# A change to a kernel

A Trainium2 kernel in raw Bass. Each change is traced through the code before it is run; then its result is given, and at the end why.

## The inputs

The reference program's inputs, by name, type and shape:

~~~text
L0_attn_x: float32 [2, 2048, 256]
L0_attn_w_qkv: float32 [768, 256]
L0_attn_b_qkv: float32 [768]
L0_attn_w_o: float32 [256, 256]
L0_attn_b_o: float32 [256]
L0_ffn_W_Q: float32 [256, 256]
L0_ffn_W_K: float32 [256, 256]
L0_ffn_W_O: float32 [256, 256]
L0_ffn_W_inv: float32 [256, 256]
L0_ffn_V_fwd: float32 [8, 256, 64]
L0_ffn_W_fwd: float32 [8, 256, 64]
L0_ffn_U_fwd: float32 [8, 256, 64]
L0_ffn_b_fwd: float32 [8, 256]
L0_ffn_V_inv: float32 [8, 256, 64]
L0_ffn_W_inv_exp: float32 [8, 256, 64]
L0_ffn_U_inv: float32 [8, 256, 64]
L0_ffn_b_inv: float32 [8, 256]
L0_ffn_router_w1: float32 [256, 256]
L0_ffn_router_b1: float32 [256]
L0_ffn_router_w2: float32 [8, 256]
L0_ffn_router_b2: float32 [8]
L0_ffn_alpha_bi: float32 []
L0_ffn_expert_bias: float32 [8]
L1_attn_w_qkv: float32 [256, 768]
L1_attn_b_qkv: float32 [768]
L1_attn_w_out: float32 [256, 256]
L1_attn_b_out: float32 [256]
L1_ffn_weight: float32 [256, 256]
L1_ffn_gate_w: float32 [8, 256]
L1_ffn_lora_U: float32 [8, 16, 256]
L1_ffn_lora_V: float32 [8, 256, 16]
~~~

## The kernel

This version passes the check below. Parts that the changes do not touch are left out, as marked.

~~~python
from contextlib import ExitStack
import concourse.bass as bass
from concourse import mybir
F32 = mybir.dt.float32
F32R = mybir.dt.float32r
BF16 = mybir.dt.bfloat16
I32 = mybir.dt.int32
ALU = mybir.AluOpType
ACT = mybir.ActivationFunctionType
AX = mybir.AxisListType
P = 128
B, T, D, H = 2, 2048, 256, 16
C = D // H
# ... lines 14 to 17 left out
KT = T // P
E, R = 8, 64
KR = E * R
E1, R1 = 8, 16
G = 4
NG = B * H // G
VW = 32
REACH = 64
WIN = P + 2 * REACH
# ... lines 27 to 40 left out
def f32(ap):
    return ap.bitcast(F32)
def split_matmul(nc, out, stationary, moving, n_k, start, stop):
    last = None
    passes = [(k, s, m) for k in range(n_k) for s, m in ((0, 0), (0, 1), (1, 0))]
    for n, (k, s, m) in enumerate(passes):
# ... lines 47 to 49 left out
class Names:
# ... lines 51 to 62 left out
    def sem(self, name):
        sem = self.nc.alloc_semaphore(name=f"{self.tag}_{name}")
        self.sems.append(sem)
        return sem
def phase_weights(nc, W, I):
    with ExitStack() as ctx:
# ... lines 69 to 72 left out
        raw_qkv = n.sb("raw_qkv", [P, 2, DK, 3 * D])
        raw_o = n.sb("raw_o", [P, 2, DK, D])
        raw_g = n.sb("raw_g", [P, DK, E1 + E1 * R1 + D])
        raw_v = n.sb("raw_v", [P, 1, D])
        pos = n.sb("pos", [P, KT], I32)
        posf = n.sb("posf", [P, KT])
        lb = n.sb("lb", [64, 2])
        bank = n.ps("bank", 8 * CH)
# ... lines 81 to 83 left out
        high = n.sem("high")
        low = n.sem("low")
        step = n.sem("step")
        loads = [(square["WQ"][:], I["W_Q"], DK), (square["WK"][:], I["W_K"], DK),
# ... lines 88 to 93 left out
                 (raw_qkv[:, 0], I["w_qkvT_0"], DK), (raw_qkv[:, 1], I["w_qkv_1"], DK),
                 (raw_o[:, 0], I["w_oT_0"], DK), (raw_o[:, 1], I["w_out_1"], DK),
                 (raw_g[:, :, 0:E1], I["gateT"], DK),
                 (raw_g[:, :, E1:E1 + E1 * R1], I["lora_UT"], DK),
                 (raw_g[:, :, E1 + E1 * R1:], I["weightT"], DK),
                 (raw_v[:], I["lora_V"], 1),
                 (W["w2"][:], I["router_w2T"], DK)]
        rows = [(W["bqk"][:, l, :], I["b_qkv"][l][0:2 * D].rearrange("(m p) -> p m", p=P)) for l in (0, 1)]
        rows += [(W["bv"][:, l, :], I["b_qkv"][l][2 * D:3 * D].unsqueeze(0).broadcast_to([P, D])) for l in (0, 1)]
        rows += [(W["bo"][:, l, :], I["b_o"][l].unsqueeze(0).broadcast_to([P, D])) for l in (0, 1)]
        rows += [(W["b1"][:], I["router_b1"].rearrange("(m p) -> p m", p=P))]
        rows += [(W["alpha"][:], I["alpha"].unsqueeze(0).broadcast_to([P, 1]))]
        rows += [(lb[32 * r:32 * r + E, j:j + 1], I[k].rearrange("(p o) -> p o", o=1))
                 for r in (0, 1) for j, k in enumerate(("router_b2", "expert_bias"))]
        n_loads = len(loads) + len(rows)
        WQ, WK, WIQ, WIK = (square[k] for k in ("WQ", "WK", "WIQ", "WIK"))
        block = ctx.enter_context(nc.Block())
        @block.sync
        def _(sp):
            for dst, src, k in loads:
                sp.dma_start(dst, src.rearrange("(k p) n -> p k n", p=P)).then_inc(loaded, DMA)
        @block.scalar
        def _(act):
            with nc.allow_non_contiguous_dma("biases, a few hundred bytes"):
                for dst, src in rows:
                    act.dma_start(dst, src).then_inc(loaded, DMA)
            for m, dst in ((0, WIQ), (1, WIK)):
                act.wait_ge(product, m + 1)
                nc.scalar.activation(dst[:].rearrange("p k n -> p (k n)"), bank[:, m * CH:(m + 1) * CH],
                                     ACT.Copy).then_inc(high, 1)
            for j in range(N_SPLIT):
                act.wait_ge(product, 3 + j)
                dst = split_target(W, j)
                nc.scalar.activation(dst(0), bank[:, (2 + j % 6) * CH:(3 + j % 6) * CH],
                                     ACT.Copy).then_inc(high, 1)
# ... lines 129 to 136 stand in the diff
            for m, src in ((0, WQ), (1, WK)):
                for t in range(DK):
                    for k in range(DK):
                        last = nc.tensor.matmul(bank[:, m * CH + t * D:m * CH + (t + 1) * D],
                                                square["WinvT"][:, k, t * P:(t + 1) * P], src[:, k, :],
                                                start=(k == 0), stop=(k == DK - 1), skip_group_check=True)
                last.then_inc(product, 1)
            pe.wait_ge(high, 2)
            j = 0
            for left, right in ((WQ, "Vf"), (WIQ, "Vi"), (WK, "Wf"), (WIK, "Wi")):
                for t in range(DK):
                    if j >= 6:
                        pe.wait_ge(low, j - 5)
                    for k in range(DK):
                        last = nc.tensor.matmul(bank[:, (2 + j % 6) * CH:(3 + j % 6) * CH],
                                                left[:, k, t * P:(t + 1) * P], wide[right][:, k, :],
                                                start=(k == 0), stop=(k == DK - 1))
                    last.then_inc(product, 1)
                    j += 1
            for t in range(DK):
                pe.wait_ge(low, j - 5)
                for r, left in enumerate((WQ, WIQ)):
                    for k in range(DK):
                        o = (2 + j % 6) * CH + r * D
                        last = nc.tensor.matmul(bank[:, o:o + D], left[:, k, t * P:(t + 1) * P],
                                                square["W1T"][:, k, :], start=(k == 0),
                                                stop=(k == DK - 1), skip_group_check=True)
                last.then_inc(product, 1)
                j += 1
            for half in range(4):
                u = wide["Uf" if half < 2 else "Ui"]
                pe.wait_ge(low, j - 5)
                for r in range(2):
                    m = 2 * (half % 2) + r
                    for k in range(DK):
                        o = (2 + j % 6) * CH + r * D
                        last = nc.tensor.matmul(bank[:, o:o + D], u[:, k, m * P:(m + 1) * P],
                                                square["WOT"][:, k, :], start=(k == 0),
                                                stop=(k == DK - 1), skip_group_check=True)
                last.then_inc(product, 1)
                j += 1
            for k in range(DK):
                last = nc.tensor.matmul(bank[0:2 * E, 0:D], bT[:, k, :], square["WOT"][:, k, :],
                                        start=(k == 0), stop=(k == DK - 1))
            last.then_inc(product, 1)
        @block.vector
        def _(dve):
            for j in range(N_SPLIT):
                dve.wait_ge(high, 3 + j)
# ... lines 186 to 196 stand in the diff
            for r in (0, 1):
                nc.vector.tensor_tensor(W["b2"][32 * r:32 * r + E, :], lb[32 * r:32 * r + E, 0:1],
                                        lb[32 * r:32 * r + E, 1:2], ALU.add).then_inc(step, 1)
            nc.vector.tensor_copy(W["ident_bf"][:], W["ident"][:]).then_inc(step, 1)
            dve.wait_ge(step, 1)
            nc.vector.reciprocal(W["inv_n"][:], posf[:]).then_inc(step, 1)
        @block.gpsimd
        def _(pool):
            pool.memset(W["ident"][:], 0.0).then_inc(drawn, 1)
            pool.memset(W["mask"][:], 0.0).then_inc(drawn, 1)
            pool.memset(W["ones"][:], 1.0).then_inc(drawn, 1)
            pool.memset(W["half"][:], -0.5).then_inc(drawn, 1)
            pool.iota(pos[:], [[P, KT]], base=1, channel_multiplier=1).then_inc(drawn, 1)
            pool.wait_ge(drawn, 5)
            pool.affine_select(out=W["ident"][:], in_=W["ident"][:], compare_op=ALU.not_equal, fill=1.0,
                               base=0, pattern=[[-1, P]], channel_multiplier=1).then_inc(drawn, 1)
            pool.affine_select(out=W["mask"][:], in_=W["mask"][:], compare_op=ALU.is_ge, fill=NEG,
                               base=0, pattern=[[1, WIN]], channel_multiplier=-1).then_inc(drawn, 1)
            pool.wait_ge(drawn, 7)
            pool.affine_select(out=W["mask"][:], in_=W["mask"][:], compare_op=ALU.is_ge, fill=NEG,
                               base=2 * REACH, pattern=[[-1, WIN]], channel_multiplier=1).then_inc(drawn, 1)
N_DRAWN = 8
N_SPLIT = 14
def split_target(W, j):
    if j < 8:
        name, branch, t = ("AQ" if j < 4 else "BK"), (j // 2) % 2, j % 2
        return lambda part: W[name][:, part, t, branch * KR:(branch + 1) * KR]
    if j < 10:
        return lambda part: W["RT"][:, part, j - 8, :]
# ... lines 226 to 237 stand in the diff
    NQ, NV = (2, 1) if first else (4, 2)
    with ExitStack() as ctx:
        n = Names(nc, ctx, f"p{layer}")
        stats = n.sb("stats", [P, 2, TT, 6])
        mean_var = n.sb("mean_var", [P, 2, TT, 2])
        var_eps = n.sb("var_eps", [P, 2, TT])
        rstd = n.sb("rstd", [P, 2, TT])
        xn = n.sb("xn", [P, 2, TT, D])
        xT = n.sb("xT", [P, 2, 2, DK, CH], F32R)
        cum = n.sb("cum", [P, DK, CH])
        carry = n.sb("carry", [P, 2, DK])
        cT = n.sb("cT", [P, 2, 2, DK, CH], F32R) if first else None
        parts = n.sb("parts", [P, 4, 3, CH], BF16)
        rest = n.sb("rest", [P, 2, CH])
        v_out = n.sb("v_out", [P, 2, TT, H, VW])
        gelu = n.sb("gelu", [P, 2, DK, CH]) if first else None
        logT = n.sb("logT", [64, CH]) if first else None
        ps_t = n.ps("ps_t", DK * CH)
        ps_qk = n.ps("ps_qk", NQ * CH)
        ps_v = n.ps("ps_v", NV * CH)
        ps_h = n.ps("ps_h", 2 * CH) if first else None
        ps_l = n.ps("ps_l", CH) if first else None
        x_loaded = [n.sem(f"x_loaded{u}") for u in range(2)]
        stat = n.sem("stat")
        eps_ready = n.sem("eps_ready")
        rstd_ready = n.sem("rstd_ready")
        xn_ready = n.sem("xn_ready")
# ... lines 265 to 308 left out
        def store_turned(sp, i, u):
# ... lines 310 to 312 left out
            for part in range(2):
                for k in range(DK):
                    sp.dma_start(S["xT"][u, part, k, :, tok], f32(xT[:, u, part, k, :])
                                 ).then_inc(stored[u], DMA)
            if first:
                wait_apart(sp, c_low, DK * (c + 1), passed)
                for part in range(2):
                    for k in range(DK):
                        sp.dma_start(S["cT"][u, part, k, :, tok], f32(cT[:, u, part, k, :])
# ... lines 322 to 369 left out
        def _(pool):
            def third_parts(i, u):
                for m in range(4):
                    pool.wait_ge(part2, 4 * (2 * i + u) + m + 1)
                    pool.tensor_tensor(parts[:, m, 2, :], rest[:, m % 2, :], parts[:, m, 1, :],
                                       ALU.subtract).then_inc(part3, 1)
# ... lines 376 to 389 left out
        def _(dve):
            def statistics(i, u):
# ... lines 392 to 400 left out
                nc.vector.tensor_scalar(var_eps[:, u], mean_var[:, u, :, 1], EPS, None, ALU.add
                                        ).then_inc(eps_ready, 1)
            def normalise(i, u):
                c = 2 * i + u
                dve.wait_ge(rstd_ready, c + 1)
                for t in range(TT):
                    nc.vector.tensor_scalar(xn[:, u, t], xn[:, u, t], mean_var[:, u, t, 0:1],
                                            rstd[:, u, t:t + 1], ALU.subtract, ALU.mult).then_inc(xn_ready, 1)
            def transposed(i, u):
# ... lines 410 to 414 left out
                for k in range(DK):
                    dve.wait_ge(t_high, DK * c + k + 1)
                    nc.vector.tensor_tensor(xT[:, u, 1, k, :], ps_t[:, k * CH:(k + 1) * CH],
                                            f32(xT[:, u, 0, k, :]), ALU.subtract).then_inc(t_low, 1)
                    if first:
                        nc.vector.tensor_tensor_scan(cum[:, k, :], W["ones"][:, 0:CH],
                                                     ps_t[:, k * CH:(k + 1) * CH], carry[:, u, k:k + 1],
                                                     ALU.mult, ALU.add).then_inc(cum_done, 1)
                if first:
                    dve.wait_ge(cum_done, cum_seed + DK * (c + 1))
                    nc.vector.tensor_copy(carry[:, u, :], cum[:, :, CH - 1]).then_inc(carry_done, 1)
                    for k in range(DK):
                        dve.wait_ge(c_high, DK * c + k + 1)
                        nc.vector.tensor_tensor(cT[:, u, 1, k, :], cum[:, k, :], f32(cT[:, u, 0, k, :]),
                                                ALU.subtract).then_inc(c_low, 1)
            def rests(i, u, ms):
                for m in ms:
# ... lines 432 to 434 left out
                    nc.vector.scalar_tensor_tensor(rest[:, m % 2, :], ps_qk[:, (m % NQ) * CH:(m % NQ + 1) * CH],
                                                   W["bqk"][:, layer, m:m + 1], parts[:, m, 0, :],
                                                   ALU.add, ALU.subtract).then_inc(rest_ready, 1)
            def values(i, u):
                for half in range(2):
# ... lines 440 to 442 left out
                    nc.vector.tensor_tensor(
# ... lines 444 to 447 left out
                        .broadcast_to([P, 2, H, C]), ALU.add).then_inc(v_done, 1)
# ... lines 449 to 486 left out
        def _(act):
            def turned(i, u):
                c = 2 * i + u
                act.wait_ge(stored[u], chunk_stores * (i + 1))
                for k in range(DK):
                    act.wait_ge(t_ready, c + 1)
                    nc.scalar.activation(xT[:, u, 0, k, :], ps_t[:, k * CH:(k + 1) * CH], ACT.Copy
                                         ).then_inc(t_high, 1)
                if first:
                    for k in range(DK):
                        act.wait_ge(cum_done, cum_seed + DK * c + k + 1)
                        nc.scalar.activation(cT[:, u, 0, k, :], cum[:, k, :], ACT.Copy).then_inc(c_high, 1)
            def chunk(i, u):
                c = 2 * i + u
                for m in range(4):
# ... lines 502 to 504 left out
                    nc.scalar.activation(parts[:, m, 0, :], ps_qk[:, (m % NQ) * CH:(m % NQ + 1) * CH],
                                         ACT.Identity, bias=W["bqk"][:, layer, m:m + 1]).then_inc(part1, 1)
                    act.wait_ge(rest_ready, NQ + j + 1)
                    nc.scalar.activation(parts[:, m, 1, :], rest[:, m % 2, :], ACT.Copy).then_inc(part2, 1)
            def router(i, u):
                c = 2 * i + u
                for r in range(2):
                    for m in range(DK):
                        act.wait_ge(h_ready, 4 * c + 2 * r + m + 1)
                        o = (m % 2) * CH
                        nc.scalar.activation(gelu[:, r, m, :], ps_h[:, o:o + CH], ACT.Gelu,
                                             bias=W["b1"][:, m:m + 1]).then_inc(gelu_done, 1)
                act.wait_ge(log_ready, c + 1)
                act.wait_ge(lt_ready, c + 1)
                for r in range(2):
                    last = nc.scalar.activation(logT[32 * r:32 * r + E, :], ps_l[32 * r:32 * r + E, :],
                                                ACT.Identity, bias=W["b2"][32 * r:32 * r + E, :])
                    last.then_inc(logT_done, 1)
            act.sem_inc(gelu_done, 2)
            if first:
                nc.scalar.activation(logT[:], W["ones"][0:64, 0:CH], ACT.Copy).then_inc(logT_clear, 1)
# ... lines 526 to 540 left out
        def _(pe):
# ... lines 542 to 550 left out
            def queries_keys(i, u):
                c = 2 * i + u
                pe.wait_ge(t_low, t_low_seed + DK * (c + 1))
                w = W[f"qkv{layer}"]
# ... lines 555 to 559 left out
            def values(i, u, half):
                c = 2 * i + u
                w = W[f"qkv{layer}"]
# ... lines 563 to 609 left out
def load_group(sp, K, Q, S, kq_loaded, g, par, k_cols, k_off):
    b, f0 = g // NG2, (g % NG2) * G * C
    for row, k_part, q_part in PART_ROWS:
        def rows_of(which, part, t0, n):
            return S["parts"][which, ds(b, 1), part, ds(f0, G * C), t0:t0 + n].rearrange(
                "o (h c) t -> c (o h) t", h=G)
        dst = K[row:row + C, ds(par * (G * k_cols), G * k_cols)].rearrange("c (h t) -> c h t", h=G)
        sp.dma_start(dst[:, :, k_off:k_off + T], rows_of(1, k_part, 0, T)).then_inc(kq_loaded, DMA)
        for qc in range(NCH):
            dst = Q[row:row + C, ds(par * (G * T) + qc * G * CH, G * CH)]
            sp.dma_start(dst.rearrange("c (h t) -> c h t", h=G), rows_of(0, q_part, qc * CH, CH)
# ... lines 621 to 632 left out
def phase_attend_full(nc, W, S):
    scale = 1.0 / D ** 0.5
# ... lines 635 to 642 left out
    with ExitStack() as ctx:
        n = Names(nc, ctx, "a0")
        K = n.sb("K", [NROWS, 2 * G * T], BF16)
        Q = n.sb("Q", [NROWS, 2 * G * T], BF16)
# ... lines 647 to 655 left out
        ps_s = n.ps("ps_s", 4 * CH)
# ... lines 657 to 670 left out
        exp_done = n.sem("exp_done")
# ... lines 672 to 700 left out
        def _(pool):
            def store_maxima(c):
                pool.wait_ge(m_low, c + 1)
                for part in range(2):
                    pool.dma_start(Q[ROW_M + part:ROW_M + part + 1, ds((c % (2 * NCH)) * (G * CH), G * CH)],
                                   m_parts[:, part, :]).then_inc(m_loaded, DMA)
# ... lines 707 to 722 left out
        def _(dve):
            def split_maxima(c):
# ... lines 725 to 730 left out
                nc.vector.tensor_tensor(m_parts[:, 1, :], turned, m_parts[:, 0, :], ALU.subtract
# ... lines 732 to 746 left out
            def normalise(it):
# ... lines 748 to 750 left out
                nc.vector.reciprocal(recip[:], turned[:, :, :, C]).then_inc(o_recip, 1)
                dve.wait_ge(o_recip, it + 1)
                dve.wait_ge(o_stored, DMA * (it + 1))
                nc.vector.tensor_tensor(o_out[:], turned[:, :, :, 0:C],
                                        recip[:].unsqueeze(3).broadcast_to([P, TT, G, C]), ALU.mult
# ... lines 756 to 775 left out
        def _(act):
            def iteration(it):
                for j in range(NS):
# ... lines 779 to 781 left out
                    nc.scalar.activation(prob[:, j % 4, :], ps_s[:, (j % 2) * 2 * CH:(j % 2 + 1) * 2 * CH],
                                         ACT.Exp, scale=scale).then_inc(exp_done, 1)
                act.wait_ge(pv_done, 2 + KT * (it + 1))
                act.wait_ge(o_turned, it + 1)
                nc.scalar.activation(oT[:], ps_o[:], ACT.Copy).then_inc(oT_ready, 1)
            constant_rows(act, K, Q, W, rows_set, zeros_set)
            act.sem_inc(exp_done, 2)
            nc.scalar.activation(oT[:], W["ones"][:], ACT.Copy).then_inc(oT_ready, 1)
# ... lines 790 to 792 left out
        def _(pe):
# ... lines 794 to 826 left out
            def scores(it, j):
                half = ((it // NCH) % 2) * (G * T)
                pe.wait_ge(exp_done, NS * it + j + 1)
                for r in range(2):
                    h = 2 * (j % 2) + r
                    last = nc.tensor.matmul(
                        ps_s[:, (2 * (j % 2) + r) * CH:(2 * (j % 2) + r + 1) * CH],
# ... lines 834 to 836 left out
            def add_values(it, kt):
# ... lines 838 to 841 left out
                pe.wait_ge(exp_done, 2 + NS * it + 2 * kt + 2)
# ... lines 843 to 889 left out
def phase_attend_band(nc, W, S):
    scale = 1.0 / C ** 0.5
# ... lines 892 to 897 left out
    with ExitStack() as ctx:
        n = Names(nc, ctx, "a1")
        K = n.sb("K", [NROWS, 2 * GK], BF16)
        Q = n.sb("Q", [NROWS, 2 * GQ], BF16)
# ... lines 902 to 911 left out
        ps_s = n.ps("ps_s", 4 * CH)
# ... lines 913 to 928 left out
        exp_done = n.sem("exp_done")
# ... lines 930 to 958 left out
        def _(pool):
            def store_maxima(c):
                pool.wait_ge(m_low, c + 1)
                for part in range(2):
                    pool.dma_start(Q[ROW_M + part:ROW_M + part + 1, ds((c % (2 * NCH)) * (G * CH), G * CH)],
                                   m_parts[:, part, :]).then_inc(m_loaded, DMA)
# ... lines 965 to 989 left out
        def _(dve):
            def split_maxima(c):
# ... lines 992 to 996 left out
                nc.vector.tensor_tensor(m_parts[:, 1, :], ps_m[0:G * TT, 0:P], m_parts[:, 0, :],
                                        ALU.subtract).then_inc(m_low, 1)
            def maxima(c, lo, hi):
                if lo == 0 and (not isinstance(c, int) or c > 0):
                    dve.wait_ge(nm_ready, c)
                for k in range(lo, hi):
                    if k % 2 == 0:
                        wait_apart(dve, a_ready, G * TT // 2 * c + k // 2 + 1, passed)
                    nc.vector.tensor_tensor_reduce(masked[:, k % 4, :], ps_a[:, (k % 4) * WIN:(k % 4 + 1) * WIN],
                                                   W["mask"][:], 1.0, 3 * NEG, ALU.add, ALU.max,
                                                   maxes[:, k:k + 1]).then_inc(a_done, 1)
            def whole_maxima(c):
# ... lines 1009 to 1011 left out
                nc.vector.tensor_scalar(neg_max[:], maxes[:], -1.0, None, ALU.mult).then_inc(nm_ready, 1)
            def normalise(c):
                dve.wait_ge(o_turned, c + 1)
                turned = ps_m[:].rearrange("p (a h w) -> p a h w", a=TT, h=G)
                nc.vector.reciprocal(recip[:], turned[:, :, :, C]).then_inc(o_recip, 1)
                dve.wait_ge(o_recip, c + 1)
                dve.wait_ge(o_stored, DMA * (c + 1))
                nc.vector.tensor_tensor(o_out[:], turned[:, :, :, 0:C],
                                        recip[:].unsqueeze(3).broadcast_to([P, TT, G, C]), ALU.mult
# ... lines 1021 to 1037 left out
        def _(act):
            def exponential(c, j):
# ... lines 1040 to 1042 left out
                s = ps_s[:, (j % 2) * 2 * CH:(j % 2 + 1) * 2 * CH].rearrange("p (h q) -> p h q", h=G)
                nc.scalar.activation(prob[:, j % PROBS, :, 0:hi - lo], s[:, :, 0:hi - lo], ACT.Exp,
                                     scale=scale).then_inc(exp_done, 1)
            def copy_output(c):
                act.wait_ge(pv_done, PROBS + NS * (c + 1))
                act.wait_ge(o_turned, c + 1)
                nc.scalar.activation(oT[:], ps_o[:], ACT.Copy).then_inc(oT_ready, 1)
# ... lines 1050 to 1054 left out
            act.sem_inc(exp_done, 2)
            nc.scalar.activation(oT[:], W["ones"][:], ACT.Copy).then_inc(oT_ready, 1)
# ... lines 1057 to 1066 left out
        def _(pe):
# ... lines 1068 to 1093 left out
            def scores(g, half, qc, j):
# ... lines 1095 to 1097 left out
                pe.wait_ge(exp_done, NS * (NCH * g + qc) + j + 1)
                for pair in range(2):
                    base = (j % 2) * 2 * CH + pair * CH
                    for r in range(2):
                        h = 2 * pair + r
                        nc.tensor.matmul(ps_s[:, base + r * WIN:base + r * WIN + w],
# ... lines 1104 to 1106 left out
                    for r in range(2):
                        last = nc.tensor.matmul(ps_s[:, base + r * WIN:base + r * WIN + w],
# ... lines 1109 to 1111 left out
            def add_values(g, qc, j):
# ... lines 1113 to 1119 left out
                pe.wait_ge(exp_done, 2 + NS * c + j + 1)
# ... lines 1121 to 1167 left out
def phase_router(nc, W):
    with ExitStack() as ctx:
# ... lines 1170 to 1173 left out
        inv = n.sb("inv", [P, groups])
        step = n.sem("step")
        exp_done = n.sem("exp_done")
# ... lines 1177 to 1180 left out
        def _(act):
            act.wait_ge(step, 2)
            nc.scalar.activation(W["logits"][:].rearrange("p b t r e -> p (b t r e)"),
                                 W["logits"][:].rearrange("p b t r e -> p (b t r e)"), ACT.Exp
                                 ).then_inc(exp_done, 1)
        @block.vector
        def _(dve):
            nc.vector.tensor_reduce(top[:], logits, AX.X, ALU.max).then_inc(step, 1)
            dve.wait_ge(step, 1)
            nc.vector.tensor_tensor(logits, logits, each(top), ALU.subtract).then_inc(step, 1)
            dve.wait_ge(exp_done, 1)
            nc.vector.tensor_reduce(total[:], logits, AX.X, ALU.add).then_inc(step, 1)
            dve.wait_ge(step, 3)
            nc.vector.reciprocal(inv[:], total[:]).then_inc(step, 1)
            dve.wait_ge(step, 4)
            per_token = inv[:].rearrange("p (b t r) -> p b t r", b=B, r=2)
            nc.vector.tensor_tensor(per_token, per_token,
                                    W["inv_n"][:].unsqueeze(1).unsqueeze(3).broadcast_to([P, B, KT, 2]),
                                    ALU.mult).then_inc(step, 1)
            dve.wait_ge(step, 5)
            inverse = inv[:].rearrange("p (t r) -> p t r", r=2)[:, :, 1]
            nc.vector.tensor_scalar(inverse, inverse, W["alpha"][:], None, ALU.mult).then_inc(step, 1)
            dve.wait_ge(step, 6)
            nc.vector.tensor_tensor(logits, logits, each(inv), ALU.mult).then_inc(step, 1)
# ... lines 1205 to 1209 left out
def store_and_load(sp, passed, x1_done, stored, x_io, out_dram, load):
    def store(i, u):
        wait_apart(sp, x1_done, 2 + TILES_BODY * i + TT * (u + 1), passed)
# ... lines 1213 to 1225 left out
def phase_combine_experts(nc, W, S, x_dram, out_dram):
    with ExitStack() as ctx:
# ... lines 1228 to 1241 left out
        eg = n_.sb("eg", [P, D])
        gate = n_.sb("gate", [P, 2, D])
# ... lines 1244 to 1246 left out
        ps_out = n_.ps("ps_out", CH)
# ... lines 1248 to 1258 left out
        high = n_.sem("high")
        low = n_.sem("low")
        out_ready = n_.sem("out_ready")
        exp_done = n_.sem("exp_done")
        bias_done = n_.sem("bias_done")
        step = n_.sem("step")
        out_read = n_.sem("out_read")
        wtile_done = n_.sem("wtile_done")
        mixed = n_.sem("mixed")
        x1_done = n_.sem("x1_done")
# ... lines 1269 to 1272 left out
        def _(sp):
            def load(i, u):
                tok = ds(i * CH, CH)
                for part in range(2):
                    for k in range(DK):
                        sp.dma_start(f32(xT[:, u, part, k, :]), S["xT"][u, part, k, :, tok]).then_inc(loaded[u], DMA)
                        sp.dma_start(f32(cT[:, u, part, k, :]), S["cT"][u, part, k, :, tok]).then_inc(loaded[u], DMA)
# ... lines 1280 to 1283 left out
            store_and_load(sp, passed, x1_done, stored, x_io, out_dram, load)
        @block.tensor
        def _(pe):
# ... lines 1287 to 1303 left out
            def turn(i, j):
# ... lines 1305 to 1308 left out
                pe.wait_ge(low, 3 * (n + 1))
# ... lines 1310 to 1320 left out
            def out(i, j):
                n = TILES_BODY * i + j
                pe.wait_ge(out_read, n + 1)
                pe.wait_ge(high, 4 * (n + 1))
                pe.wait_ge(low, 3 + 3 * (n + 1))
                split_matmul(nc, ps_out[:, 0:D], lambda s, k: aT[:, s, k * P:(k + 1) * P],
                             lambda s, k: W["o0"][:, s, k, :], DK, True, True)
                split_matmul(nc, ps_out[:, D:2 * D], lambda s, k: pT[:, s, k * P:(k + 1) * P],
                             lambda s, k: W["UO"][:, s, k, :], 2 * KR // P, True, False)
                nc.tensor.matmul(ps_out[:, D:2 * D], wT[:], W["bO"][:], start=False, stop=True,
# ... lines 1331 to 1333 left out
                for j in range(TILES_BODY):
                    turn(i, j)
                    if ahead(i, j, 1, more):
                        front(*ahead(i, j, 1, more))
                    out(i, j)
            front(0, 0)
            with pe.Fori(0, NCH - 1) as i:
                body(i, True)
            body(NCH - 1, False)
        @block.scalar
        def _(act):
            def copies(i, j):
                n = TILES_BODY * i + j
                act.wait_ge(out_ready, n + 1)
                act.wait_ge(m_ready, n + 1)
                nc.scalar.activation(aT[:, 0, :], ps_m[:, 0:D], ACT.Copy).then_inc(high, 1)
                nc.scalar.activation(wT[:], ps_m[0:2 * E, D:D + P], ACT.Copy).then_inc(high, 1)
                for half in range(2):
                    act.wait_ge(pt_ready, 2 * n + half + 1)
                    nc.scalar.activation(pT[:, 0, half * CH:(half + 1) * CH],
                                         ps_pt[:, half * CH:(half + 1) * CH], ACT.Copy).then_inc(high, 1)
            def left(i, j):
                n = TILES_BODY * i + j
                act.wait_ge(xv_ready, n + 1)
                act.wait_ge(prod_done, n + 1)
                nc.scalar.activation(xv[:], ps_xv[:], ACT.Copy).then_inc(xv_copied, 1)
            def exponential(i, j):
# ... lines 1361 to 1367 stand in the diff
                    copies(i, j)
                    if ahead(i, j, 1, more):
                        left(*ahead(i, j, 1, more))
                    exponential(i, j)
            left(0, 0)
            with act.Fori(0, NCH - 1) as i:
                body(i, True)
            body(NCH - 1, False)
        @block.vector
        def _(dve):
            def rests(i, j):
                n = TILES_BODY * i + j
                dve.wait_ge(high, 4 * n + 2)
                nc.vector.tensor_tensor(aT[:, 1, :], ps_m[:, 0:D], f32(aT[:, 0, :]), ALU.subtract).then_inc(low, 1)
                for half in range(2):
                    dve.wait_ge(high, 4 * n + 3 + half)
                    nc.vector.tensor_tensor(pT[:, 1, half * CH:(half + 1) * CH],
                                            ps_pt[:, half * CH:(half + 1) * CH],
                                            f32(pT[:, 0, half * CH:(half + 1) * CH]), ALU.subtract).then_inc(low, 1)
            def product(i, j):
                n = TILES_BODY * i + j
                dve.wait_ge(xv_copied, 1 + n + 1)
                dve.wait_ge(cy_ready, n + 1)
                dve.wait_ge(wprod_done, n + 1)
                nc.vector.tensor_tensor(prod[:], ps_cy[:], xv[:], ALU.mult).then_inc(prod_done, 1)
            dve.sem_inc(prod_done, 1)
            dve.sem_inc(low, 3)
            dve.sem_inc(out_read, 1)
            def body(i, more):
                for j in range(TILES_BODY):
# ... lines 1398 to 1401 left out
                    gate_steps(nc, dve, n, sums[:, slot], sums[:, slot], (bias_done, n + 1),
                               gate[:, slot], eg[:], ps_out[:, 0:D], ps_out[:, D:2 * D],
                               exp_done, step, out_read, x1_done)
# ... lines 1405 to 1409 left out
        def _(pool):
            def bias(i, j):
# ... lines 1412 to 1415 left out
                pool.wait_ge(x1_done, n + 1)
                pool.tensor_tensor(sums[:, j % 2], xn[:, u, t], W["bo"][:, 0], ALU.add).then_inc(bias_done, 1)
            def weighted(i, j):
                u, t = order[j]
                n = TILES_BODY * i + j
                pool.wait_ge(prod_done, 1 + n + 1)
                if not isinstance(n, int) or n > 0:
                    pool.wait_ge(pt_ready, 2 * n)
                pool.tensor_tensor(wprod[:].rearrange("p (e r) -> p e r", r=R),
                                   prod[:].rearrange("p (e r) -> p e r", r=R),
                                   wtile[:, j].unsqueeze(2).broadcast_to([P, 2 * E, R]), ALU.mult
                                   ).then_inc(wprod_done, 1)
            pool.sem_inc(wprod_done, 1)
            pool.sem_inc(x1_done, 2)
            def router_weights(i, u, tiles_out):
                if tiles_out is not None:
                    wait_apart(pool, out_ready, 1 + tiles_out, passed)
                pool.tensor_copy(wtile[:, u * TT:(u + 1) * TT, :],
                                 W["logits"][:, u, ds(i * TT, TT), :, :]
                                 .rearrange("p t r e -> p t (r e)")).then_inc(wtile_done, 1)
                pool.wait_ge(wtile_done, 2 * i + u + 1)
            def body(i, more):
                for j in range(TILES_BODY):
                    u, t = order[j]
                    if j == TT - 2:
                        router_weights(i, 1, TILES_BODY * i)
                    if j == TILES_BODY - 2 and more:
                        router_weights(i + 1, 0, TILES_BODY * i + TT)
                    if ahead(i, j, 1, more):
# ... lines 1445 to 1469 stand in the diff
def phase_combine_lora(nc, W, S, x_dram, out_dram):
    NGT = E1 + E1 * R1
    with ExitStack() as ctx:
        n_ = Names(nc, ctx, "c1")
        x_io = n_.sb("x_io", [P, 2, TT, D])
        att = n_.sb("att", [P, 2, TT, D])
        xT = n_.sb("xT", [P, 2, 2, DK, CH], F32R)
        neg_top = n_.sb("neg_top", [P, 1])
        ge = n_.sb("ge", [P, E1])
        total = n_.sb("total", [P, 1])
        inv = n_.sb("inv", [P, 1])
        weight = n_.sb("weight", [P, E1])
        wt = n_.sb("wt", [P, 2, E1 * R1])
        turned = n_.sb("turned", [P, 2, 2, D + P], F32R)
        sums = n_.sb("sums", [P, 2, D])
        eg = n_.sb("eg", [P, 2, D])
        gate = n_.sb("gate", [P, 2, D])
        OUTS = 4
        ps_gt = n_.ps("ps_gt", 2 * CH)
        ps_out = n_.ps("ps_out", OUTS * CH)
        ps_m = n_.ps("ps_m", 2 * CH)
        passed = n_.sem("passed")
        loaded = [n_.sem(f"loaded{u}") for u in range(2)]
        x_loaded = [n_.sem(f"x_loaded{u}") for u in range(2)]
        stored = [n_.sem(f"stored{u}") for u in range(2)]
        gt_ready = n_.sem("gt_ready")
        soft = n_.sem("soft")
# ... lines 1497 to 1499 left out
        high = n_.sem("high")
        low = n_.sem("low")
        out_ready = n_.sem("out_ready")
        exp_done = n_.sem("exp_done")
        step = n_.sem("step")
        out_read = n_.sem("out_read")
        mixed = n_.sem("mixed")
        x1_done = n_.sem("x1_done")
# ... lines 1508 to 1511 left out
        def _(sp):
            def load(i, u):
                tok = ds(i * CH, CH)
                for part in range(2):
                    for k in range(DK):
                        sp.dma_start(f32(xT[:, u, part, k, :]), S["xT"][u, part, k, :, tok]).then_inc(loaded[u], DMA)
# ... lines 1518 to 1521 left out
            def store(i, u):
                wait_apart(sp, x1_done, 2 + TILES_BODY * i + TT * (u + 1), passed)
# ... lines 1524 to 1540 left out
        def _(pe):
            def front(i, j):
                u, t = order[j]
                n = TILES_BODY * i + j
                gt, g = (j % 2) * CH, (j % OUTS) * CH
# ... lines 1546 to 1549 left out
                split_matmul(nc, ps_gt[:, gt:gt + NGT], x, lambda s, k: W["gate"][:, s, k, 0:NGT], DK,
                             True, True).then_inc(gt_ready, 1)
                pe.wait_ge(out_read, n + 1)
                split_matmul(nc, ps_out[:, g:g + D], x, lambda s, k: W["gate"][:, s, k, NGT:], DK,
                             True, False)
            def turn(i, j):
# ... lines 1556 to 1558 left out
                pe.wait_ge(low, n + 1)
# ... lines 1560 to 1565 left out
            def out(i, j):
                n = TILES_BODY * i + j
                g = (j % OUTS) * CH
                pe.wait_ge(high, n + 1)
                pe.wait_ge(low, 2 + n + 1)
                split_matmul(nc, ps_out[:, g + D:g + 2 * D], lambda s, k: turned[:, j % 2, s, k * P:(k + 1) * P],
                             lambda s, k: W["o1"][:, s, k, :], DK, False, True)
                split_matmul(nc, ps_out[:, g:g + D], lambda s, k: turned[:, j % 2, s, D:D + P],
                             lambda s, k: W["loraV"][:, s, 0, :], 1, False, True).then_inc(out_ready, 1)
            pe.sem_inc(out_ready, 2)
            def body(i, more):
                for j in range(TILES_BODY):
                    if ahead(i, j, 2, more):
                        front(*ahead(i, j, 2, more))
                    if ahead(i, j, 1, more):
                        turn(*ahead(i, j, 1, more))
                    out(i, j)
            front(0, 0)
            front(0, 1)
            turn(0, 0)
            with pe.Fori(0, NCH - 1) as i:
                body(i, True)
            body(NCH - 1, False)
        @block.scalar
        def _(act):
            def softmax(i, j):
                n = TILES_BODY * i + j
                gt = (j % 2) * CH
                act.wait_ge(soft, 3 * n + 1)
                nc.scalar.activation(ge[:], ps_gt[:, gt:gt + E1], ACT.Exp, bias=neg_top[:], accum_out=total[:]
                                     ).then_inc(ge_done, 1)
            def copies(i, j):
                n = TILES_BODY * i + j
                act.wait_ge(out_ready, n + 1)
                act.wait_ge(m_ready, n + 1)
                o = (j % 2) * CH
                nc.scalar.activation(turned[:, j % 2, 0, :], ps_m[:, o:o + D + P], ACT.Copy).then_inc(high, 1)
            def exponential(i, j):
                n = TILES_BODY * i + j
# ... lines 1605 to 1611 stand in the diff
                    if ahead(i, j, 2, more):
                        softmax(*ahead(i, j, 2, more))
                    if ahead(i, j, 1, more):
                        copies(*ahead(i, j, 1, more))
                    exponential(i, j)
            softmax(0, 0)
            softmax(0, 1)
            copies(0, 0)
            with act.Fori(0, NCH - 1) as i:
                body(i, True)
            body(NCH - 1, False)
        @block.vector
        def _(dve):
            def maximum(i, j):
                n = TILES_BODY * i + j
                gt = (j % 2) * CH
                dve.wait_ge(gt_ready, n + 1)
                nc.vector.tensor_reduce(neg_top[:], ps_gt[:, gt:gt + E1], AX.X, ALU.max, negate=True
                                        ).then_inc(soft, 1)
            def gates(i, j):
                n = TILES_BODY * i + j
                gt = (j % 2) * CH
# ... lines 1634 to 1640 stand in the diff
                nc.vector.tensor_tensor(wt[:, j % 2].rearrange("p (e r) -> p e r", r=R1),
                                        ps_gt[:, gt + E1:gt + NGT].rearrange("p (e r) -> p e r", r=R1),
                                        weight[:].unsqueeze(2).broadcast_to([P, E1, R1]), ALU.mult
                                        ).then_inc(wt_done, 1)
            def rest(i, j):
                n = TILES_BODY * i + j
                o = (j % 2) * CH
                dve.wait_ge(high, n + 1)
                nc.vector.tensor_tensor(turned[:, j % 2, 1, :], ps_m[:, o:o + D + P],
                                        f32(turned[:, j % 2, 0, :]), ALU.subtract).then_inc(low, 1)
            dve.sem_inc(wt_done, 2)
            dve.sem_inc(low, 2)
            dve.sem_inc(out_read, OUTS)
            def body(i, more):
                for j in range(TILES_BODY):
                    two, one = ahead(i, j, 2, more), ahead(i, j, 1, more)
                    if two:
                        maximum(*two)
                    if one:
                        rest(*one)
                    if two:
                        gates(*two)
                    n, slot, g = TILES_BODY * i + j, j % 2, (j % OUTS) * CH
                    gate_steps(nc, dve, n, sums[:, slot], W["bo"][:, 1], (x1_done, n + 1),
                               gate[:, slot], eg[:, slot], ps_out[:, g + D:g + 2 * D],
                               ps_out[:, g:g + D], exp_done, step, out_read, x1_done)
            maximum(0, 0)
            gates(0, 0)
            maximum(0, 1)
            rest(0, 0)
            gates(0, 1)
            with dve.Fori(0, NCH - 1) as i:
                body(i, True)
            body(NCH - 1, False)
        @block.gpsimd
        def _(pool):
            pool.sem_inc(x1_done, 2)
            with pool.Fori(0, NCH) as i:
                for j in range(TILES_BODY):
                    u, t = order[j]
# ... lines 1681 to 1687 stand in the diff
        W = {
            "AQ": n.sb("AQ", [P, 2, DK, 2 * KR], F32R), "BK": n.sb("BK", [P, 2, DK, 2 * KR], F32R),
            "RT": n.sb("RT", [P, 2, DK, 2 * D], F32R), "UO": n.sb("UO", [P, 2, 2 * KR // P, D], F32R),
            "bO": n.sb("bO", [2 * E, D]), "w2": n.sb("w2", [P, DK, E]),
            "qkv0": n.sb("qkv0", [P, 2, DK, 3 * D], F32R), "qkv1": n.sb("qkv1", [P, 2, DK, 3 * D], F32R),
            "o0": n.sb("o0", [P, 2, DK, D], F32R), "o1": n.sb("o1", [P, 2, DK, D], F32R),
            "gate": n.sb("gate", [P, 2, DK, E1 + E1 * R1 + D], F32R),
            "loraV": n.sb("loraV", [P, 2, 1, D], F32R),
            "bqk": n.sb("bqk", [P, 2, 4]), "bv": n.sb("bv", [P, 2, D]), "bo": n.sb("bo", [P, 2, D]),
            "b1": n.sb("b1", [P, DK]), "b2": n.sb("b2", [64, 1]), "alpha": n.sb("alpha", [P, 1]),
            "ident": n.sb("ident", [P, P]), "ident_bf": n.sb("ident_bf", [P, P], BF16),
            "mask": n.sb("mask", [P, WIN]), "mask_bf": n.sb("mask_bf", [P, WIN], BF16),
            "ones_bf": n.sb("ones_bf", [P, ROW_TILE], BF16), "zeros_bf": n.sb("zeros_bf", [P, ROW_TILE], BF16),
            "neg_bf": n.sb("neg_bf", [2 * G, P], BF16),
            "ones": n.sb("ones", [P, CH]), "half": n.sb("half", [P, TT]),
            "inv_n": n.sb("inv_n", [P, KT]),
            "logits": n.sb("logits", [P, B, KT, 2, E]),
        }
        S = {
            "xn": nc.dram_tensor("s_xn", [B, T, D], F32).ap(),
            "x1": nc.dram_tensor("s_x1", [B, T, D], F32).ap(),
            "xT": nc.dram_tensor("s_xT", [B, 2, DK, P, T], F32).ap(),
            "cT": nc.dram_tensor("s_cT", [B, 2, DK, P, T], F32).ap(),
            "parts": nc.dram_tensor("s_parts", [2, B, 3, D, T], BF16).ap(),
            "v": nc.dram_tensor("s_v", [B, NG2, P, KT, G * VW], F32).ap(),
            "att": nc.dram_tensor("s_att", [NIT + 1, CH, G * C], F32).ap(),
        }
# ... lines 1715 to 1722 left out
def layouts(a):
    import numpy as np
    wide = lambda w: w.transpose(1, 0, 2).reshape(w.shape[1], -1)
    lay = {
# ... lines 1727 to 1741 left out
        "lora_UT": a["L1_ffn_lora_U"].reshape(E1 * R1, D).T,
        "lora_V": a["L1_ffn_lora_V"].transpose(0, 2, 1).reshape(E1 * R1, D),
# ... lines 1744 to 1750 left out
    arrays, I = {}, {}
    for name, a in layouts({k: np.asarray(v) for k, v in inputs.items()}).items():
        arrays[f"in_{name}"] = a
        I[name] = nc.dram_tensor(f"in_{name}", a.shape, mybir.dt.from_np(a.dtype), kind="ExternalInput").ap()
    for pair in ("b_qkv", "b_o"):
        I[pair] = (I[f"{pair}_0"], I[f"{pair}_1"])
# ... lines 1757 to 1760 left out
~~~

## The check

Each version is built for the chip and then run in the instruction-level simulator with its race detector on. The run must end, and the outputs must be finite and agree with the reference within bounds. A version can fail by a data race, a semaphore race, a deadlock, NaN or inf, wrong values, a read of memory that it has not written, or a refusal by the build. The simulator fills memory that was never written with NaN and refuses most reads of bytes that still belong to an earlier tile. The race detector takes semaphore waits and drains, with what follows from them, as order. Queue order serves between TensorE's matmuls and transposes, except in the row-tile case below; on another engine it does not order a compute instruction's write after an earlier compute instruction's read, whatever the distance. It also counts as data races, when nothing orders them, two engines on one PSUM bank and 32-partition quadrant, reads included; two matmuls from different row tiles of one tiling mode into one bank and quadrant; and two Pool instructions in which different Q7 cores both read or both write the same 16 partitions, the cores being counted from each operand's start partition. A wait on an engine's compute instruction covers its earlier compute instructions. Most reads of SBUF or PSUM bytes last written under another tensor's name are refused, padding included.

## Change 1, to the kernel above

~~~diff
--- before.py
+++ after.py
@@ -129,8 +129,8 @@
             act.wait_ge(product, 3 + N_SPLIT)
             nc.scalar.activation(W["bO"][:], bank[0:2 * E, 0:D], ACT.Copy).then_inc(high, 1)
             act.wait_ge(loaded, DMA * n_loads)
-            for dst, src in plain_splits(W, raw_qkv, raw_o, raw_g, raw_v):
-                nc.scalar.activation(dst(0), src, ACT.Copy).then_inc(high, 1)
+            for dst, src, factor in plain_splits(W, raw_qkv, raw_o, raw_g, raw_v):
+                nc.scalar.activation(dst(0), src, ACT.Copy, scale=factor).then_inc(high, 1)
         @block.tensor
         def _(pe):
             pe.wait_ge(loaded, DMA * n_loads)
@@ -186,11 +186,12 @@
                 dst = split_target(W, j)
                 nc.vector.tensor_tensor(dst(1), bank[:, (2 + j % 6) * CH:(3 + j % 6) * CH], f32(dst(0)),
                                         ALU.subtract).then_inc(low, 1)
-            for i, (dst, src) in enumerate(plain_splits(W, raw_qkv, raw_o, raw_g, raw_v)):
+            for i, (dst, src, factor) in enumerate(plain_splits(W, raw_qkv, raw_o, raw_g, raw_v)):
                 dve.wait_ge(high, 4 + N_SPLIT + i)
-                nc.vector.tensor_tensor(dst(1), src, f32(dst(0)), ALU.subtract).then_inc(low, 1)
+                nc.vector.scalar_tensor_tensor(dst(1), src, factor, f32(dst(0)), ALU.mult, ALU.subtract
+                                               ).then_inc(low, 1)
             dve.wait_ge(drawn, N_DRAWN)
-            nc.vector.tensor_copy(posf[:], pos[:]).then_inc(step, 1)
+            nc.vector.tensor_scalar(posf[:], pos[:], 2.0, None, ALU.mult).then_inc(step, 1)
             for name, value in (("ones_bf", 1.0), ("zeros_bf", 0.0), ("neg_bf", NEG)):
                 nc.vector.memset(W[name][:], value).then_inc(step, 1)
             nc.vector.tensor_copy(W["mask_bf"][:], W["mask"][:]).then_inc(step, 1)
@@ -226,12 +227,14 @@
     m = 2 * (j - 10)
     return lambda part: W["UO"][:, part, m:m + 2, :].rearrange("p m n -> p (m n)")
 def plain_splits(W, raw_qkv, raw_o, raw_g, raw_v):
+    base = E1 + E1 * R1
     out = []
     for l in (0, 1):
-        out.append((lambda part, l=l: W[f"qkv{l}"][:, part], raw_qkv[:, l]))
-        out.append((lambda part, l=l: W[f"o{l}"][:, part], raw_o[:, l]))
-    out.append((lambda part: W["gate"][:, part], raw_g[:]))
-    out.append((lambda part: W["loraV"][:, part], raw_v[:]))
+        out.append((lambda part, l=l: W[f"qkv{l}"][:, part], raw_qkv[:, l], 1.0))
+        out.append((lambda part, l=l: W[f"o{l}"][:, part], raw_o[:, l], 1.0))
+    out.append((lambda part: W["gate"][:, part, :, 0:base], raw_g[:, :, 0:base], 1.0))
+    out.append((lambda part: W["gate"][:, part, :, base:], raw_g[:, :, base:], 0.5))
+    out.append((lambda part: W["loraV"][:, part], raw_v[:], 1.0))
     return out
 def phase_project(nc, W, S, x_dram, layer):
     first = layer == 0
@@ -1361,7 +1364,7 @@
                 n = TILES_BODY * i + j
                 act.wait_ge(out_ready, 1 + n + 1)
                 act.wait_ge(out_read, n + 1)
-                nc.scalar.activation(eg[:], ps_out[:, D:2 * D], ACT.Exp, scale=-1.0).then_inc(exp_done, 1)
+                nc.scalar.activation(eg[:], ps_out[:, D:2 * D], ACT.Tanh).then_inc(exp_done, 1)
             act.sem_inc(xv_copied, 1)
             def body(i, more):
                 for j in range(TILES_BODY):
@@ -1445,25 +1448,22 @@
                         bias(*ahead(i, j, 1, more))
                         weighted(*ahead(i, j, 1, more))
                     residual(pool, TILES_BODY * i + j, x_io[:, u, t], sums[:, j % 2], gate[:, j % 2],
-                             out_read, mixed, x1_done)
+                             out_read, step, mixed, x1_done)
             router_weights(0, 0, None)
             bias(0, 0)
             weighted(0, 0)
             with pool.Fori(0, NCH - 1) as i:
                 body(i, True)
             body(NCH - 1, False)
-def gate_steps(nc, dve, n, s_sum, bias, bias_ready, gate, eg, ps_s, ps_g, exp_done, step, out_read, x1_done):
+def gate_steps(nc, dve, n, s_sum, bias, bias_ready, gate, half_tanh, ps_s, ps_g, exp_done, step, out_read, x1_done):
     dve.wait_ge(exp_done, n + 1)
-    nc.vector.tensor_scalar(eg, eg, 1.0, None, ALU.add).then_inc(step, 1)
     dve.wait_ge(*bias_ready)
     nc.vector.tensor_tensor(s_sum, ps_s, bias, ALU.add).then_inc(step, 1)
-    dve.wait_ge(step, 3 * n + 1)
-    nc.vector.reciprocal(eg, eg).then_inc(step, 1)
     dve.wait_ge(x1_done, n + 1)
-    dve.wait_ge(step, 3 * n + 3)
-    nc.vector.tensor_tensor(gate, ps_g, eg, ALU.mult).then_inc(out_read, 1)
-def residual(pool, n, x, s, gate, out_read, mixed, x1_done, seed=1):
+    nc.vector.scalar_tensor_tensor(gate, half_tanh, 1.0, ps_g, ALU.add, ALU.mult).then_inc(out_read, 1)
+def residual(pool, n, x, s, gate, out_read, step, mixed, x1_done, seed=1):
     pool.wait_ge(out_read, seed + n + 1)
+    pool.wait_ge(step, n + 1)
     pool.tensor_tensor(s, s, gate, ALU.mult).then_inc(mixed, 1)
     pool.wait_ge(mixed, n + 1)
     pool.tensor_tensor(x, x, s, ALU.add).then_inc(x1_done, 1)
@@ -1605,7 +1605,7 @@
                 g = (j % OUTS) * CH
                 act.wait_ge(out_ready, 2 + n + 1)
                 act.wait_ge(out_read, OUTS + n - 1)
-                nc.scalar.activation(eg[:, j % 2], ps_out[:, g:g + D], ACT.Exp, scale=-1.0
+                nc.scalar.activation(eg[:, j % 2], ps_out[:, g:g + D], ACT.Tanh
                                      ).then_inc(exp_done, 1)
             def body(i, more):
                 for j in range(TILES_BODY):
@@ -1634,7 +1634,7 @@
                 dve.wait_ge(ge_done, n + 1)
                 nc.vector.reciprocal(inv[:], total[:]).then_inc(soft, 1)
                 dve.wait_ge(soft, 3 * n + 2)
-                nc.vector.tensor_scalar(weight[:], ge[:], inv[:], 1.0 / R1, ALU.mult, ALU.mult).then_inc(soft, 1)
+                nc.vector.tensor_scalar(weight[:], ge[:], inv[:], 0.5 / R1, ALU.mult, ALU.mult).then_inc(soft, 1)
                 dve.wait_ge(soft, 3 * n + 3)
                 if not isinstance(n, int) or n > 1:
                     dve.wait_ge(m_ready, n - 1)
@@ -1681,7 +1681,7 @@
                     if t == 0:
                         wait_apart(pool, x_loaded[u], DMA * (i + 1), passed)
                     residual(pool, TILES_BODY * i + j, x_io[:, u, t], sums[:, j % 2], gate[:, j % 2],
-                             out_read, mixed, x1_done, OUTS)
+                             out_read, step, mixed, x1_done, OUTS)
 def recurrent_blocks(nc, I, out):
     with ExitStack() as ctx:
         n = Names(nc, ctx, "k")
~~~

### Trace

**1. Hunks in order.**
- ACT plain splits: `plain_splits` now gives a factor; Copy takes `scale=factor`, still `high` +1 each.
- DVE plain splits: the low part becomes `scalar_tensor_tensor(dst(1), src, factor, f32(dst(0)), mult, subtract)`, `low` +1. `posf` becomes 2·pos, `step` +1.
- `plain_splits`: six entries become seven; the gate is cut at `base` = 8 + 8·16 = 136, factor 0.5 above it.
- Experts ACT: `eg` = Tanh(`ps_out[:, D:2D]`).
- `gate_steps`: two ops on `eg` and two `step` waits go; `step` falls from 3 to 1 per tile. `residual` gains a `step` wait.
- Lora ACT: Tanh into `eg[:, j % 2]`. Lora DVE: `0.5 / R1`. The lora residual call passes `step`.

**2. Counts in the weight phase.** `high` gets 2 (WIQ, WIK), 14 splits and 1 for bO = 17 before the plain splits. Plain split i brings 18 + i, and DVE waits `4 + N_SPLIT + i` = 18 + i. For i = 0 that is 18; for i = 6 it is 24, the seventh increment. The extra entry fits because both engines enumerate the same list. `low` on PE is waited for at `j - 5`, at most 8 with j = 13, and DVE makes those 14 increments before the plain ones. The extra increment reaches no printed wait.

**3. Coverage and shapes.** `W["gate"]` is [P, 2, 2, 392], since 136 + 256 = 392. Columns 0:136 and 136:392 of both parts are written, so PE finds no hole. Source slices `raw_g[:, :, 0:base]` and `[:, :, base:]` match as [P, 2, 136] and [P, 2, 256], and the DMAs filled exactly those columns (gateT, lora_UT, weightT). The `low` operand is src·factor − high; 0.5 is an exact power of two, so the split keeps its precision. The argument order agrees with the `rest` call in `rests`. All operands are SBUF tensors starting at partition 0.

**4. posf.** Input `pos` is int32 up to 2048; the Trainium skill's VectorE page says integers are converted to fp32 and exact below 2^24, and 4096 is well inside. The op is still the first `step` increment, so `dve.wait_ge(step, 1)` guards `reciprocal(W["inv_n"], posf)`. `inv_n` becomes 1/(2n).

**5. Does the halving of inv_n give the right value in layer 0?** The target is the old gate: g / (1 + exp(−g)). The new one is (1 + tanh(p))·p, equal to it when p = g/2. Here `ps_out[:, D:2D]` sums pT·UO and wT·bO. pT comes from turning `wprod` = prod · wtile, and wT from turning `wtile`. `wtile` copies `logits`, multiplied by `inv`, which took `inv_n` after the softmax; both r branches and the alpha factor are linear. So every term is halved once. `prod`, `xv` and `ps_cy` do not contain wtile, so nothing is halved twice. `ps_out[:, 0:D]` is aT·o0, unscaled, as s needs. The only printed reader of `inv_n` is the router phase; lines 449–486 and 1205–1209 are left out, and no fault is inferred from them.

**6. Layer 1.** The gate sum is x·weightT (factor 0.5) plus turned(wt)·loraV. wt = gt[E1:NGT] · weight; gt uses unscaled columns 0:136, and `weight` carries 0.5/R1. `loraV` stays 1.0. Both terms are halved once. The softmax reads `ps_gt[:, gt:gt+E1]`, also unscaled. The values agree.

**7. New gate op.** `scalar_tensor_tensor(gate, half_tanh, 1.0, ps_g, ALU.add, ALU.mult)` has one SBUF and one PSUM tensor input, within the one-PSUM-input rule, and writes fp32 to SBUF. (tanh + 1)·ps_g is the wanted form. Tanh saturates, so large |p| stays finite.

**8. The removed step waits.** They guarded `eg` between add, reciprocal and multiply; DVE now only reads `eg`, after `exp_done`. Could another DVE write-after-read have leaned on them? In lora, `weight` is rewritten by gates(n) after `soft` 3n+2, an increment by the reciprocal issued after the previous wt multiply, so that wait covers the read. `inv` was read by the weight op, waited for at `soft` 3n+3 in the previous gates. `neg_top` is read by ACT and covered by `ge_done`. `wt`, `turned` and `prod` are read by other engines and keep their own waits. In experts, `aT`, `pT` and `prod` are likewise read elsewhere. Nothing loses its order.

**9. eg reuse.** Experts, one slot: tanh(n) waits `out_read` n+1 with seed 1; n = 0 passes on the seed, n = 5 needs six, so gate(4) has finished reading `eg`. Lora, two slots: `OUTS + n - 1` with seed 4 means gate(n−2) has completed; n = 2 needs 5, gate(0). Last tile, n = NCH·TILES_BODY − 1, follows the same count.

**10. PSUM banks.** Experts use one bank. PE writes tile n after `out_read` n+1, which covers gate(n−1) and, being later on DVE, the s_sum read before it. ACT reads after `out_ready`; DVE reads after `exp_done` n+1; the next tanh waits for gate. PE, ACT and DVE are serial there. In lora, tanh(n) and the DVE reads of n−1 lie in different banks of four, and PE `front(n)` waits for gate(n−4), itself after that tile's tanh.

**11. sums and gate.** DVE writes s_sum(n) in slot n % 2 after `bias_done` n+1 (experts) or `x1_done` n+1 (lora), whose seed 2 makes it tile n−2's residual. The gate write also waits `x1_done` n+1. Pool waits `out_read` seed+n+1 and `step` n+1. `step` has one increment per tile: n = 0 needs 1, n = 1 needs 2. All come from DVE alone, in order, so the new wait names s_sum(n) exactly.

**12. Deadlock?** s_sum(n) precedes gate(n) on DVE and needs nothing from residual(n). It needs bias(n), which needs residual(n−2). For n = 0 and 1 seed 2 serves. The cycle does not form.

**13. Calls.** Both `residual` calls pass `out_read, step, mixed, x1_done`; lora adds `OUTS` as seed. `gate_steps` keeps its parameter positions, and `step` exists in both phases.

**14. Weighing.** No fault was found in values, counts or order. The riskiest new access is the Pool multiply reading `s` and `gate` after the DVE step waits went; `pool.wait_ge(step, n + 1)` beside the `out_read` wait closes it. Remaining doubt is in hidden readers of `inv_n` and builder checks. The forecast is a pass.

Verdict before the run: it passes the check (chance of passing: 88 in 100).

### Result

The version passed the check. It also gave the right result on a Trainium2 chip.

## Why change 1 passed

A near version failed with a data race:

~~~text
PsumBankConflict: PSUM bank conflict (core 0): DVE READ(c0_ps_out) and the earlier PE WRITE(c0_ps_out) both use PSUM bank 6, partitions 0-31, and nothing orders them: the earlier instruction is PE instruction #7142 and engine DVE is only synchronized with PE instructions through #7121.
Prior Instruction I-5227 :  PE Matmult out=[dt.float32@c0_ps_out_set+256:[[512, 128], [1, 256]]] in=[dt.float32r@k_UO_set+1024:[[4096, 128], [1, 256]], dt.float32r@c0_pT_set+1536:[[2048, 128], [1, 128]]] start_tensor_calc=False stop_tensor_calc=False tile_size=(128, 128) tile_position=(0, 0) 
[cut]
~~~

From that version to this one:

~~~diff
--- before.py
+++ after.py
@@ -1457,8 +1457,8 @@
             body(NCH - 1, False)
 def gate_steps(nc, dve, n, s_sum, bias, bias_ready, gate, half_tanh, ps_s, ps_g, exp_done, step, out_read, x1_done):
+    dve.wait_ge(exp_done, n + 1)
     dve.wait_ge(*bias_ready)
     nc.vector.tensor_tensor(s_sum, ps_s, bias, ALU.add).then_inc(step, 1)
     dve.wait_ge(x1_done, n + 1)
-    dve.wait_ge(exp_done, n + 1)
     nc.vector.scalar_tensor_tensor(gate, half_tanh, 1.0, ps_g, ALU.add, ALU.mult).then_inc(out_read, 1)
 def residual(pool, n, x, s, gate, out_read, step, mixed, x1_done, seed=1):
~~~

The easiest place to break was the first PSUM read in `gate_steps`, whose `eg` steps were removed. In the experts phase `ps_out[:, 0:D]` and `ps_out[:, D:2 * D]` share one 2 KiB bank, so the DVE add that reads `ps_s` must follow every matmul of the tile.

The order comes through ACT: `act.wait_ge(out_ready, 1 + n + 1)`, then the Tanh increments `exp_done`, then `dve.wait_ge(exp_done, n + 1)` stands ahead of `tensor_tensor(s_sum, ps_s, bias, ALU.add)`. The same wait keeps the add off the bank while ACT reads it.

The near version put that wait after the add. In experts the only waits just before the add were then `bias_done`, which Pool raises without waiting for this tile's matmuls. The message names a DVE read of `c0_ps_out` against PE instruction #7142, a UO·pT matmul writing at offset 256, with DVE synchronized only through #7121. The part shown does not print the DVE instruction, but of the two reads of `ps_out` in `gate_steps` only the `ps_s` add stands ahead of the moved wait; the gate op still follows it.

The deciding rule, two engines on one bank and quadrant with nothing ordering them, comes from the check and the message; the Trainium skill's PSUM page reports the collision as a real error on trn2. In the other direction, PE waits `out_read`, raised by the later gate op, so a new tile cannot overtake either DVE read.

The trace in hindsight. The forecast was right. Step 10 decided it: "ACT reads after `out_ready`; DVE reads after `exp_done` n+1" is the chain whose loss the near version's message shows. Step 14 ranked the Pool multiply as the riskiest access, though under the check's rule that a wait on an engine's compute instruction covers its earlier compute instructions, the `out_read` wait already covers the `s_sum` add; the PSUM add was the tighter place. The pass settles the open doubts of steps 5 and 14 about unseen readers of `inv_n` and builder checks, and the chip run gave the right result. Any readers of `inv_n` in left-out lines remained unread.

To carry over. When steps are removed from a routine whose first PSUM read depends on a wait for another engine's result, check that this wait still stands ahead of the first read of the bank, not only ahead of the operand it names.
